# A change to a kernel

A Trainium2 kernel in raw Bass. Each change is traced through the code before it is run; then its result is given, and at the end why.

## The inputs

From the reference program:

~~~python
kernel_name = 'mk_decoder_preln_d2_seqx_r4_3afa53'
~~~

The reference program's inputs, by name, type and shape:

~~~text
x: float32 [8, 512, 256]
ctx_1024: float32 [8, 512, 256]
mask_Bx1x1xS2_if1: int32 [8, 1, 1, 512]
L0_attn_weight_qkv: float32 [256, 768]
L0_attn_out_w: float32 [256, 256]
L0_attn_out_b: float32 [256]
L0_xattn_Wq: float32 [256, 16]
L0_xattn_bq: float32 [16]
L0_xattn_Wout: float32 [256, 256]
L0_xattn_bout: float32 [256]
L0_ffn_Wg: float32 [256, 32]
L0_ffn_W1: float32 [32, 256, 128]
L0_ffn_W2: float32 [32, 128, 256]
L0_ffn_W3: float32 [32, 256, 128]
L0_ffn_Ws1: float32 [256, 256]
L0_ffn_Ws2: float32 [256, 256]
L0_ffn_Ws3: float32 [256, 256]
L1_attn_A: float32 [256]
L1_attn_BC: float32 [256, 256]
L1_xattn_Wv: float32 [16, 16]
L1_xattn_Wk: float32 [16, 16]
L1_xattn_Wq: float32 [16, 16]
L1_xattn_Wo: float32 [256, 256]
L1_xattn_bo: float32 [256]
L1_ffn_wg: float32 [64, 256]
L1_ffn_shared_w1: float32 [1536, 256]
L1_ffn_shared_w2: float32 [256, 768]
L1_ffn_expert_w1: float32 [64, 1536, 256]
L1_ffn_expert_w2: float32 [64, 256, 768]
~~~

## The kernel

This version passes the check below. Parts that the changes do not touch are left out, as marked.

~~~python
from contextlib import ExitStack
import numpy as np
import concourse.bass as bass
from concourse import mybir
from concourse.alu_op_type import AluOpType as ALU
F32 = mybir.dt.float32
F16 = mybir.dt.float16
BF16 = mybir.dt.bfloat16
I32 = mybir.dt.int32
U32 = mybir.dt.uint32
ACT = mybir.ActivationFunctionType
AX = mybir.AxisListType
P = 128
B, S, D = 8, 512, 256
NT = B * S // P
TB = S // P
DC = D // P
PLACES = 160
# ... lines 19 to 27 left out
class Kit:
    def __init__(self, nc, ctx, prefix):
        self.nc, self.ctx, self.prefix = nc, ctx, prefix
    def sb(self, name, shape, dtype=F32):
        return self.ctx.enter_context(self.nc.sbuf_tensor(self.prefix + name, shape, dtype))
    def ps(self, name, shape, dtype=F32):
        return self.ctx.enter_context(self.nc.psum_tensor(self.prefix + name, shape, dtype))
# ... lines 35 to 51 left out
class Norm:
# ... lines 53 to 61 left out
    def spread(self, dve, nth):
        nc, half_diff, var = self.nc, self.half_diff, self.var
        ts = bass.ds(nth * self.tiles, self.tiles)
# ... lines 65 to 74 left out
    def root(self, dve, nth):
        dve.wait_ge(self.dev_ready, nth + 1)
        dve.sem_inc(self.passed, 1)
        chain = Chain(dve, self.chained)
        chain.turn(nth * self.LINKS + self.LINKS - 1)
        chain.link(self.nc.vector.reciprocal(self.rstd[:, bass.ds(nth * self.tiles, self.tiles)], self.dev[:]))
# ... lines 81 to 83 left out
def mix_attention(nc, ctx, x, ident, ident_bf, stats, mean, rstd, x_in, x_loaded, w_qkv, out_wT, out_b, zero, zero_ready, meanwhile):
    with ExitStack() as own:
# ... lines 86 to 105 left out
        turned = k.ps("turned", [P, 2, S])
        proj = k.ps("proj", [P, 2, S])
        score = k.ps("score", [P, 2, S])
        outp = k.ps("outp", [P, 2, S])
# ... lines 110 to 122 left out
        with nc.Block() as block:
            @block.sync
            def _(sp):
# ... lines 126 to 136 left out
                for n in range(TURNS):
                    sp.wait_ge(x_loaded[n], 16)
                    sp.sem_inc(x_ready, 1)
# ... lines 140 to 157 left out
            def _(pe):
                pe.sem_inc(batch_done, 2)
                pe.wait_ge(ident_done, 2)
                pe.wait_ge(w_ready, 1)
                with pe.Fori(0, TURNS) as i:
# ... lines 163 to 214 left out
                    for sl in range(2):
# ... lines 216 to 226 left out
                        pe.sem_inc(batch_done, 1)
            @block.scalar
            def _(act):
                act.sem_inc(turned_free, 2)
                act.sem_inc(score_free, 2)
# ... lines 232 to 258 left out
            def _(dve):
                def sums(n):
                    dve.wait_ge(x_ready, n + 1)
                    dve.sem_inc(norm.passed, 1)
# ... lines 263 to 265 left out
                def normed(n):
# ... lines 267 to 269 left out
                    for sl in range(2):
                        b = n * 2 + sl
                        for j in range(TB):
                            t = b * TB + j
                            for half, cols in enumerate((slice(0, 4, 3), slice(1, 3))):
                                last = nc.vector.tensor_scalar(
                                    xn[:, sl, j, half * P:(half + 1) * P].rearrange("p (a c) -> p a c", a=2),
                                    x[:, t, :].rearrange("p (a c) -> p a c", a=4)[:, cols, :],
                                    mean[:, bass.ds(t, 1)], rstd[:, bass.ds(t, 1)], ALU.subtract, ALU.mult)
                            last.then_inc(xn_ready, 1)
                dve.sem_inc(proj_free, 2)
                dve.sem_inc(out_free, 2)
# ... lines 282 to 360 left out
def mix_correlation(nc, ctx, x, ident, stats, mean, rstd, given, h_dram, c_dram, at_end):
    with ExitStack() as own:
# ... lines 363 to 366 left out
        TOP = int(2 * np.log(S))
# ... lines 368 to 391 left out
        tp = k.ps("tp", [P, 4, S])
        acc = k.ps("acc", [P, 2, S])
        misc = k.ps("misc", [P, 2, S])
# ... lines 395 to 406 left out
        with nc.Block() as block:
            @block.sync
            def _(sp):
# ... lines 410 to 415 left out
                sp.dma_start(h_skew[:], bass.AP(tensor=h_dram.tensor, offset=0, ap=[[2 * S + 1, P], [1, S]])).then_inc(h_back, 16)
# ... lines 417 to 419 left out
                for j in range(TB):
                    sp.dma_start(hankel[:, j, :], bass.AP(tensor=c_dram.tensor, offset=j * P, ap=[[1, P], [1, S + 1]]))\
# ... lines 422 to 581 left out
        self.first, self.last = self.static and b == 0, self.static and b == B - 1
# ... lines 583 to 591 left out
def mix_heads(nc, ctx, x, ident, ident_bf, stats, mean, rstd, ctx_in, mask_in, w_vT, w_kT, w_qT, w_oT, b_o, part_rows, mask_dram,
              outputs, gathered, place, decay_in, w_bc, earlier):
    with ExitStack() as own:
# ... lines 595 to 634 left out
        hid = xT
# ... lines 636 to 639 left out
        wide = k.ps("wide", [P, 2, 2, S])
        slim = k.ps("slim", [P, 3, S])
        pv = k.ps("pv", [P, S])
# ... lines 643 to 660 left out
        TOP = place.shape[2]
# ... lines 662 to 768 left out
        with nc.Block() as block:
# ... lines 770 to 837 left out
            def _(pool):
# ... lines 839 to 845 left out
                def gathers(r, first, last):
                    for m in range(first, last):
                        n, j = m // TB, m % TB
                        wait(pool, gathered[j], (r * TOP + n) * 16)
                        nc.gpsimd.indirect_dma_start(out=x[:, r * TB + j, :], out_offset=None, in_=outputs[:, :],
                                                     in_offset=bass.IndirectOffsetOnAxis(ap=place[:, r * TB + j, n:n + 1], axis=0),
                                                     compute_op=ALU.add).then_inc(gathered[j], 16)
                def gathered_rows(r, tiles):
                    for j in tiles:
                        wait(pool, gathered[j], r * TOP * 16)
                        for n in range(TOP):
                            nc.gpsimd.indirect_dma_start(out=row(r, j, n), out_offset=None, in_=outputs[:, :],
                                                         in_offset=bass.IndirectOffsetOnAxis(ap=place[:, r * TB + j, n:n + 1], axis=0))\
# ... lines 859 to 890 left out
                pool.sem_inc(passed, 1)
# ... lines 892 to 920 left out
            def _(pe):
# ... lines 922 to 999 left out
                def combine(r, item, at):
# ... lines 1001 to 1004 left out
                    else:
                        pe.wait_ge(rec_loaded, 32)
                        pe.wait_ge(scanned, r * DC + DC)
                        for j in range(2):
                            tile = (2 * item[2] + j) * P
                            for c in range(DC):
                                last = nc.tensor.matmul(wide[:, at, 0, j * D:(j + 1) * D], hid[:, c, tile:tile + P], wbc[:, c, :],
# ... lines 1012 to 1057 left out
                pe.sem_inc(pv_done, TB)
# ... lines 1059 to 1081 left out
            def _(act):
                act.sem_inc(pv_free, 1)
# ... lines 1084 to 1154 left out
            def _(dve):
                def normed(bt):
                    for j in range(TB):
                        t = bt.b * TB + j
                        nc.vector.tensor_scalar(xn[:, j, :], x[:, t, :], mean[:, bass.ds(t, 1)], rstd[:, bass.ds(t, 1)],
# ... lines 1160 to 1196 left out
                def finish(b, n, uses, at):
# ... lines 1198 to 1200 left out
                    xs = x[:, bass.ds(b * TB + 2 * (n - 1), 2), :].rearrange("p j n -> p (j n)")
# ... lines 1202 to 1222 left out
                def gathered_sums(r, pair):
                    for j in (2 * pair, 2 * pair + 1):
                        dve.wait_ge(gathered[j], (r + 1) * (16 * TOP))
                    dve.sem_inc(passed, 1)
                    sums(r * TB + 2 * pair, 2)
                def mean_of(t, n, count):
                    ts, h, vs = bass.ds(t, n), half_diff[:, 0:n], var[:, 0:n]
# ... lines 1230 to 1234 left out
                def var_of(t, n):
                    ts, h, vs = bass.ds(t, n), half_diff[:, 0:n], var[:, 0:n]
# ... lines 1237 to 1239 left out
                def root_of(t, n, nth):
                    dve.wait_ge(dev_ready, nth + 1)
                    dve.sem_inc(passed, 1)
                    chain.link(nc.vector.reciprocal(rstd[:, bass.ds(t, n)], dev[:, 0:n]))
                def rec_norm(r, pair):
                    if pair == 0:
                        wait(dve, turned_ready, (r - 1) * 2 + 2)
                    for j in (2 * pair, 2 * pair + 1):
                        t = r * TB + j
                        nc.vector.tensor_scalar(xn[:, j, :], x[:, t, :], mean[:, bass.ds(t, 1)], rstd[:, bass.ds(t, 1)],
                                                ALU.subtract, ALU.mult).then_inc(rec_normed, 1)
                def combine(r, item, uses, at):
# ... lines 1252 to 1254 left out
                    if item[0] == "rtp":
                        c = item[2]
                        nc.vector.tensor_tensor_scan(hid[:, c, :], decay[:, c:c + 1].to_broadcast([P, S]), wide[:, at, 0, :], 0.0,
                                                     ALU.mult, ALU.add).then_inc(scanned, 1)
                    else:
                        xs = x[:, bass.ds(r * TB + 2 * item[2], 2), :].rearrange("p j n -> p (j n)")
                        nc.vector.tensor_tensor(xs, xs, wide[:, at, 0, :], ALU.add).then_inc(rec_added, 1)
                def added_sums(r, pair):
                    dve.wait_ge(rec_added, r * 2 + pair + 1)
                    dve.sem_inc(passed, 1)
# ... lines 1265 to 1291 left out
                                mean_of(2 * TB, TB, 20)
                                var_of(2 * TB, TB)
                                root_of(2 * TB, TB, 4)
                            if bt.combines:
                                if (g, n) in NORM_AT:
                                    rec_norm(r2, NORM_AT.index((g, n)))
                                if (g, n) in REC_AT:
                                    item = REC_AT[g, n]
                                    combine(r2, item, wide_use(bt, item), wide_slot(bt, item))
                                if (g, n) in ADDED_AT:
                                    added_sums(r2, ADDED_AT.index((g, n)))
                                if (g, n) in SUMS_AT and bt.gathers:
                                    gathered_sums(r3, SUMS_AT.index((g, n)))
                                many = 2 * TB if bt.gathers else TB
                                if (g, n) == CHAIN_AT[0]:
                                    mean_of(r2 * TB, many, bt.b * 8 + 28 if bt.gathers else 8 * B)
                                if (g, n) == CHAIN_AT[1]:
                                    var_of(r2 * TB, many)
                                if (g, n) == (NG - 1, NSTEP - 1):
                                    root_of(r2 * TB, many, bt.b + 5)
                    if bt.first:
                        assert chain.n == BEFORE_LOOP
                def norm_all(t, n, count, nth):
                    mean_of(t, n, count)
                    var_of(t, n)
                    root_of(t, n, nth)
                BEFORE_LOOP = 6 * LINKS
                add_rows(0)
                for at, item in enumerate(BEFORE):
                    if item == ("rtp", 0, 0):
                        norm_all(0, TB, 4, 0)
                        for pair in range(2):
                            rec_norm(0, pair)
                    if item == ("prep", 0, 1):
                        for pair in range(2):
                            added_sums(0, pair)
                        norm_all(0, TB, 8, 1)
                        normed(Batch(0, 0))
                        add_rows(1)
                    if item == ("rtp", 1, 0):
                        norm_all(TB, TB, 12, 2)
                        for pair in range(2):
                            rec_norm(1, pair)
                    if item == ("energy", 0, 1, 0):
                        for pair in range(2):
                            added_sums(1, pair)
                        norm_all(TB, TB, 16, 3)
                    if item[0] == "energy":
                        maxima(item[2], item[3], at, at % 2)
                    elif item[0] == "prep" and item[2] in (2, 3):
                        residue(0, item[2] - 2, at, at % 2)
                    elif item[0] != "prep":
                        combine(item[1], item, at, at % 2)
                    if item == ("energy", 0, 1, 1):
                        rows(0, 0, 0, 0, 0)
                all_batches(dve, batch)
                turn(B * NG, 1, NG - 1, SLIM_END, SLIM_END % 3)
                for n in range(1, NFIN):
                    finish(B - 1, n, WIDE_END + n, (WIDE_END + n) % 2)
                dve.wait_ge(turned, B * NG)
                dve.wait_ge(stats_done, NT)
def softmax_scores(nc, dve, chain, logits, nmax, total, exp_ready, exp_go):
    n = logits.shape[2]
    chain.link(nc.vector.tensor_reduce(nmax[:], logits[:], AX.X, ALU.max))
    nc.vector.tensor_tensor(logits[:], logits[:], nmax[:].unsqueeze(2).to_broadcast([P, NT, n]), ALU.subtract).then_inc(exp_go, 1)
    dve.wait_ge(exp_ready, 1)
    chain.link(nc.vector.tensor_reduce(total[:], logits[:], AX.X, ALU.add))
    chain.link(nc.vector.reciprocal(total[:], total[:]))
    chain.link(nc.vector.tensor_tensor(logits[:], logits[:], total[:].unsqueeze(2).to_broadcast([P, NT, n]), ALU.mult))
def mix_experts_routed(nc, ctx, x, ident, stats, mean, rstd, w_gate, w_in, w_out, rows_out, x_loaded, outputs, place, earlier):
    with ExitStack() as own:
        k = Kit(nc, own, "mr_")
        s = Kit(nc, ctx, "mr_")
        E, TOP, CAP, F = 32, 4, 2048, 128
        T = B * S
# ... lines 1367 to 1373 stand in the diff
        w1 = k.sb("w1", [P, E, DC, 2 * F])
        w2 = k.sb("w2", [P, E, D])
        w_loaded = s.sem("w_loaded")
        with ExitStack() as own2:
            k2 = Kit(nc, own2, "mr_s_")
            PAD, TAKEN = -2.0, -1.0
            SLOTS, ONES, GROUP = 4, 3, 2 * TB
            LAG_W, X_SLOTS = 2, 4
            BIG = 65536.0
            xg = k2.sb("xg", [P, SLOTS, TB, D + E])
            xT = k2.sb("xT", [P, X_SLOTS, DC, S])
            wg = k2.sb("wg", [P, DC, E])
            sw1 = k2.sb("sw1", [P, NS, DC, 2 * F])
            sw2 = k2.sb("sw2", [P, NS, D])
            act_out = k2.sb("act_out", [P, NS, S])
            hid = k2.sb("hid", [P, NS, S])
            gates = k2.sb("gates", [P, TB, E])
            nmax = k2.sb("nmax", [P, TB])
            total = k2.sb("total", [P, TB])
            padded = k2.sb("padded", [P, TB, E + 8])
            left = k2.sb("left", [P, TB, E + 8])
            top = k2.sb("top", [P, TB, 8])
            chosen = k2.sb("chosen", [P, TB, E])
            before = k2.sb("before", [P, TB + 1, E])
            rank = k2.sb("rank", [P, TB, E])
            first_row = k2.sb("first_row", [P, E])
            ranked_rows = k2.sb("ranked_rows", [P, NT, E])
            top_rows = k2.sb("top_rows", [P, GROUP, 8])
            row_f = k2.sb("row_f", [P, GROUP, TOP])
            tile_i = k2.sb("tile_i", [P, GROUP, TOP], I32)
            tile_f = k2.sb("tile_f", [P, NT, TOP])
            lane_f = k2.sb("lane_f", [P, NT, TOP])
            number = k2.sb("number", [P, NT])
            less_number = k2.sb("less_number", [P, NT])
            lanes = k2.sb("lanes", [P, P])
            tile_nos = k2.sb("tile_nos", [P, TILES])
            at_lane = k2.sb("at_lane", [P, ONES, TOP, P])
            at_tile = k2.sb("at_tile", [P, ONES, TOP, TILES])
            tri = k2.sb("tri", [P, P])
            ones = k2.sb("ones", [P, P])
            tile_no = k2.sb("tile_no", [P, 2])
            count_i = k2.sb("count_i", [P, E], I32)
            count = k2.sb("count", [P, E])
            tiles = k2.sb("tiles", [P, E])
            ends = k2.sb("ends", [P, E])
            past = k2.sb("past", [P, 2, E])
            table = k2.sb("table", [P, 2])
            tp = k2.ps("tp", [P, S])
            lp = k2.ps("lp", [P, S])
            hp = k2.ps("hp", [P, NS, 2, S])
            yp = k2.ps("yp", [P, 2, S])
            logit = lp[:, 0:TB * E].rearrange("p (j e) -> p j e", e=E)
            ranks = lp[:, TB * E:2 * TB * E].rearrange("p (j e) -> p j e", e=E)
            counts = lp[:, 2 * TB * E:2 * TB * E + E]
            turned_list = lp[:, 2 * TB * E + E:2 * TB * E + E + TILES]
            norm = Norm(nc, own2, ctx, "mr_", stats, mean, rstd, NT)
            wg_loaded, loaded, made, chained = s.sem("wg_loaded"), s.sem("sh_loaded"), s.sem("made"), s.sem("chained")
            rows_ready, tp_full, xT_ready, lp_full = s.sem("rows_ready"), s.sem("tp_full"), s.sem("xT_ready"), s.sem("lp_full")
            exp_go, exp_ready, top_done = s.sem("exp_go"), s.sem("exp_ready"), s.sem("top_done")
            sel_ready, rank_full, ranked = s.sem("sel_ready"), s.sem("rank_full"), s.sem("ranked")
            gated, lanes_ready, lane_off, lane_numbered = s.sem("gated"), s.sem("lanes_ready"), s.sem("lane_off"), s.sem("lane_numbered")
            lane_squared, lane_even, numbered = s.sem("lane_squared"), s.sem("lane_even"), s.sem("numbered")
            tile_made, listed, tokens_ready = s.sem("tile_made"), s.sem("listed"), s.sem("tokens_ready")
            stored = [s.sem(f"rows_stored{j}") for j in range(SLOTS)]
            h_full, silu_done, h_free = s.sem("sh_h_full"), s.sem("sh_silu_done"), s.sem("sh_h_free")
            y_full, y_free = s.sem("sh_y_full"), s.sem("sh_y_free")
            counted, tabled, table_turned = s.sem("counted"), s.sem("tabled"), s.sem("table_turned")
            with nc.Block() as block:
                @block.sync
                def _(sp):
                    sp.dma_start(wg[:], w_gate.rearrange("(c p) n -> p c n", p=P)).then_inc(wg_loaded, 16)
                    for n in range(NS):
                        sp.dma_start(sw1[:, n].rearrange("p c n -> p (c n)"), w_in[E + n]).then_inc(loaded, 16)
                        sp.dma_start(sw2[:, n, :], w_out[E + n]).then_inc(loaded, 16)
                    earlier.clear(sp)
# ... lines 1449 to 1461 left out
                def _(pool):
# ... lines 1463 to 1466 left out
                    for t, pattern, base, by_row in ((tile_no, [[P, 2]], -LAG_O, 1), (number, [[P, NT]], 0, 1),
# ... lines 1468 to 1481 left out
                def _(pe):
# ... lines 1483 to 1498 left out
                    def first(b, n, half):
                        if b and half == 0:
                            pe.wait_ge(h_free, (b - 1) * NS + n + 1)
                        for c in range(DC):
                            last = nc.tensor.matmul(hp[:, n, half, :], sw1[:, n, c, half * F:(half + 1) * F], xT[:, b % X_SLOTS, c, :],
# ... lines 1504 to 1512 left out
                    def second(b):
# ... lines 1514 to 1516 left out
                        for j in range(TB):
                            for n in range(NS):
                                last = nc.tensor.matmul(yp[:, j // 2, (j % 2) * D:(j % 2 + 1) * D],
                                                        hid[:, n, j * P:(j + 1) * P], sw2[:, n, :], start=(n == 0), stop=(n == NS - 1))
# ... lines 1521 to 1568 left out
                def _(act):
# ... lines 1570 to 1573 left out
                    def silu(b, n):
                        act.wait_ge(h_full, b * NS + n + 1)
                        nc.scalar.activation(act_out[:, n, :], hp[:, n, 0, :], ACT.Silu).then_inc(silu_done, 1)
# ... lines 1577 to 1605 left out
                def _(dve):
# ... lines 1607 to 1619 left out
                    def choice(b):
# ... lines 1621 to 1639 left out
                        dve.sem_inc(sel_ready, 1)
# ... lines 1641 to 1664 left out
                            nc.vector.tensor_tensor(at_lane[:, t % ONES], lanes[:].unsqueeze(1).to_broadcast([P, TOP, P]),
                                                    lane_f[:, t, :].unsqueeze(2).to_broadcast([P, TOP, P]), ALU.is_equal).then_inc(lane_even, 1)
                        nc.vector.tensor_tensor(at_tile[:, t % ONES], tile_nos[:].unsqueeze(1).to_broadcast([P, TOP, TILES]),
                                                tile_f[:, t, :].unsqueeze(2).to_broadcast([P, TOP, TILES]), ALU.is_equal).then_inc(tile_made, 1)
                    def hiddens(b, n):
                        dve.wait_ge(silu_done, b * NS + n + 1)
                        nc.vector.tensor_tensor(hid[:, n, :], act_out[:, n, :], hp[:, n, 1, :], ALU.mult).then_inc(h_free, 1)
                    def add(b):
                        dve.wait_ge(y_full, b + 1)
                        for m in range(2):
                            xs = x[:, b * TB + 2 * m:b * TB + 2 * m + 2, :].rearrange("p j n -> p (j n)")
                            last = nc.vector.tensor_tensor(xs, xs, yp[:, m, :], ALU.add)
                        last.then_inc(y_free, 1)
                    def first_rows():
                        dve.wait_ge(counted, 1)
                        chain.link(nc.vector.tensor_scalar(count[:], counts, float(CAP), None, ALU.min))
                        chain.link(nc.vector.tensor_scalar(count_i[:], count[:], float(P - 1), None, ALU.add))
                        chain.link(nc.vector.tensor_scalar(count_i[:], count_i[:], 7, None, ALU.arith_shift_right))
                        chain.link(nc.vector.tensor_copy(tiles[:], count_i[:]))
                        chain.link(nc.vector.tensor_tensor_scan(ends[:], ones[:, 0:E], tiles[:], 0.0, ALU.mult, ALU.add))
                        chain.link(nc.vector.tensor_tensor(first_row[:], ends[:], tiles[:], ALU.subtract))
                        chain.link(nc.vector.tensor_scalar(first_row[:], first_row[:], float(P), None, ALU.mult))
                    def table_of_tiles():
                        of_tile = [P, 2, E]
                        chain.link(nc.vector.tensor_tensor(past[:], tile_no[:].unsqueeze(2).to_broadcast(of_tile),
                                                           ends[:].unsqueeze(1).to_broadcast(of_tile), ALU.is_ge))
                        chain.link(nc.vector.tensor_reduce(table[:], past[:], AX.X, ALU.add))
                        chain.link(nc.vector.tensor_scalar(table[:], table[:], float(E - 1), None, ALU.min))
                        dve.sem_inc(tabled, 1)
                    norm.vector(dve, 0)
                    chain.tick(nc.vector.memset(padded[:], PAD))
                    chain.tick(nc.vector.memset(before[:], 0.0))
                    rows(0)
                    rows(1)
                    chain.wait()
                    dve.wait_ge(made, 6)
                    for b in range(B):
                        exponents(b)
                        if b + 2 < B:
                            rows(b + 2)
                        choice(b)
                        if b > LAG_W:
                            add(b - LAG_W - 1)
                        if b >= LAG_W:
                            for n in range(NS):
                                hiddens(b - LAG_W, n)
                        ranking(b)
                    first_rows()
                    for w in range(B - LAG_W, B - 1):
                        add(w - 1)
                        if w == B - LAG_W:
                            placing(0)
                        for n in range(NS):
                            hiddens(w, n)
                    for t in range(NT):
                        if t and t % GROUP == 0:
                            placing(t // GROUP)
                        tiles_of(t)
                        if t == 4:
                            add(B - 2)
                        if t in (6, 8):
                            hiddens(B - 1, (t - 6) // 2)
                        if t == 13:
                            add(B - 1)
                            table_of_tiles()
                    dve.wait_ge(table_turned, 1)
                    for dst, lag in ((expert_y, LAG_Y), (expert_o, LAG_O)):
                        chain.tick(nc.vector.tensor_copy(dst[:], tp[0:1, LAG_O - lag:LAG_O - lag + dst.shape[1]]))
                    dve.wait_ge(listed, NT)
                    nc.vector.tensor_copy(token[:], turned_list).then_inc(tokens_ready, 1)
                    chain.wait()
                    dve.wait_ge(y_free, B)
                    dve.wait_ge(tokens_ready, 1)
        with ExitStack() as own2:
# ... lines 1739 to 1751 stand in the diff
            hp_full, silu_done, hid_ready = s.sem("hp_full"), s.sem("silu_done"), s.sem("hid_ready")
            yp_full, y_ready, w_ready = s.sem("yp_full"), s.sem("y_ready"), s.sem("w_ready")
            LOOPS = TILES // UNROLL
            with nc.Block() as block:
                @block.gpsimd
                def _(pool):
                    for n in range(TILES):
                        if n >= UNROLL:
                            pool.wait_ge(y_ready, n - UNROLL + 1 + 2)
                        nc.gpsimd.indirect_dma_start(out=xt[:, n % UNROLL, :], out_offset=None, in_=rows_out[:, :],
                                                     in_offset=bass.IndirectOffsetOnAxis(ap=token[:, n:n + 1], axis=0))\
                            .then_inc(x_loaded[n % UNROLL], 16)
                @block.sync
                def _(sp):
                    def store(n, u):
                        sp.wait_ge(y_ready, n + 1 + 2)
                        sp.dma_start(outputs[bass.ds((n + 1) * P, P), :], y[:, u, :]).then_inc(y_stored[u], 16)
                    def steps(i, first):
                        for u in range(UNROLL):
                            if not (first and u < LAG_S):
                                store(i * UNROLL + u - LAG_S, (u - LAG_S) % UNROLL)
                    for u in range(UNROLL):
                        sp.sem_inc(y_stored[u], 16)
                    steps(0, True)
                    with sp.Fori(1, LOOPS) as i:
                        steps(i, False)
                    for u in range(UNROLL - LAG_S, UNROLL):
                        store((LOOPS - 1) * UNROLL + u, u)
                    for u in range(UNROLL):
                        sp.wait_ge(y_stored[u], LOOPS * 16 + 16)
                @block.tensor
                def _(pe):
                    regs_y = [pe.alloc_register(f"expert_y{u}") for u in range(UNROLL)]
                    def steps(i, first, last_ones):
                        for u in range(UNROLL):
                            n = i * UNROLL + u
                            if not last_ones:
                                pe.wait_ge(x_loaded[u], i * 16 + 16)
                                for c in range(DC):
                                    last = nc.tensor.transpose(xp[:, u % 2, c * P:(c + 1) * P], xt[:, u, c * P:(c + 1) * P], ident[:])
                                last.then_inc(xp_full, 1)
                            if not (first and u < LAG_Y) and not (last_ones and u > LAG_Y - 1):
                                e, v = pe.snap(regs_y[u], min_val=0, max_val=E - 1), (u - LAG_Y) % 2
                                pe.wait_ge(hid_ready, n - LAG_Y + 1)
                                pe.wait_ge(y_ready, n - LAG_Y + 1)
# ... lines 1797 to 1810 stand in the diff
                    pe.load(regs_y, expert_y[0:1, 0:UNROLL])
                    steps(0, True, False)
                    with pe.Fori(1, LOOPS) as i:
                        steps(i, False, False)
                    steps(LOOPS, False, True)
                @block.scalar
                def _(act):
                    def steps(i, first, last_ones):
                        for u in range(UNROLL):
                            n = i * UNROLL + u
                            if not last_ones:
                                act.wait_ge(xp_full, n + 1)
# ... lines 1823 to 1829 stand in the diff
                    with act.Fori(1, LOOPS) as i:
                        steps(i, False, False)
                    steps(LOOPS, False, True)
                @block.vector
                def _(dve):
                    dve.sem_inc(y_ready, 2)
                    regs = [dve.alloc_register(f"expert{u}") for u in range(UNROLL + LAG_O + AHEAD)]
                    def weights(reg, slot):
                        e = dve.snap(reg, min_val=0, max_val=E - 1)
                        nc.vector.tensor_copy(w_now[:, slot].rearrange("p c n -> p (c n)"),
                                              w1[:, bass.ds(e, 1)].rearrange("p a c n -> p (a c n)")).then_inc(w_ready, 1)
                    def steps(i, first, last_ones):
                        now = regs[0:UNROLL] if last_ones else regs
                        dve.load(now, expert_o[0:1, bass.ds(i * UNROLL, len(now))])
                        for u in range(UNROLL):
                            n = i * UNROLL + u
                            if not (first and u < LAG_O) and not (last_ones and u > LAG_O - 1):
                                v = (u - LAG_O) % UNROLL
                                dve.wait_ge(yp_full, n - LAG_O + 1)
                                dve.wait_ge(y_stored[v], i * 16 + (16 if u >= LAG_O else 0))
                                e = dve.snap(regs[u], min_val=0, max_val=E - 1)
                                nc.vector.tensor_scalar(y[:, v, :], yp[:, v % 2, 0:D], xt[:, v, bass.ds(e + D, 1)], None, ALU.mult)\
# ... lines 1852 to 1861 stand in the diff
                    with dve.Fori(1, LOOPS) as i:
                        steps(i, False, False)
                    steps(LOOPS, False, True)
GATHERED = 4
def experts_in_turn(eng, n, one):
    one(0, 0, 0, True, False)
    with eng.Fori(0, n // GATHERED - 1) as i:
        for m in range(1, GATHERED + 1):
            one(i * GATHERED + m, m % GATHERED, i + m // GATHERED, False, False)
    for m in range(1, GATHERED):
        one(n - GATHERED + m, m, n // GATHERED - 1, False, m == GATHERED - 1)
def mix_experts_sparse(nc, ctx, x, ident, stats, mean, rstd, w_gate, w_exp, sw_in, sw_out, rows, out):
    with ExitStack() as own:
        k = Kit(nc, own, "me_")
        s = Kit(nc, ctx, "me_")
        E, TOP, CAP, F = 64, 8, PLACES, 768
        T = B * S
        FC = F // P
        HALF = NT // 2
        TH = T // 2
        TAIL = CAP - P
        ROUNDS = CAP // 8
        HIDS = 8
        passed = s.sem("passed")
        lists = k.sb("lists", [P, CAP])
        index_a = k.sb("index_a", [P, E], I32)
        index_b = k.sb("index_b", [P, E // GATHERED], I32)
        tails = k.sb("tails", [TAIL, E], I32)
        w1 = k.sb("w1", [P, 2, DC, 2 * F])
        w2_first = k.sb("w2_first", [P, 2, FC, D])
        xa = k.sb("xa", [P, GATHERED, D + E])
        xb = k.sb("xb", [P, D + E])
        now_a = k.sb("now_a", [P, GATHERED, 1], I32)
        now_b = k.sb("now_b", [P, 1], I32)
        w1_loaded = [s.sem("w1_loaded0"), s.sem("w1_loaded1")]
        w2_loaded = [s.sem(f"w2_loaded{n}") for n in range(GATHERED)]
        g_loaded = [s.sem(f"g_loaded{n}") for n in range(GATHERED)]
        b_loaded = s.sem("b_loaded")
        index_ready, y_stored = s.sem("index_ready"), s.sem("y_stored")
        THIRD = DC * 2 * F // 3
        def load_w1(sp, e, place, n):
            one = w_exp[bass.ds(e, 1)].rearrange("a p n -> p (a n)")
            cols = slice(n * THIRD, (n + 1) * THIRD)
            sp.dma_start(w1[:, place % 2].rearrange("p c n -> p (c n)")[:, cols], one[:, cols]).then_inc(w1_loaded[place % 2], 16)
        def load_w2(sp, e, place, w2_of):
            one = w_exp[bass.ds(e, 1)].rearrange("a p n -> p (a n)")
            sp.dma_start(w2_of.rearrange("p c n -> p (c n)"), one[:, DC * 2 * F:]).then_inc(w2_loaded[place], 16)
        def take(pool, now, index, count):
            nc.gpsimd.tensor_copy(now, index).then_inc(index_ready, 1)
            pool.wait_ge(index_ready, count)
            pool.sem_inc(passed, 1)
        def gather(pool, e, sl, count):
            take(pool, now_a[:, sl, :], index_a[:, bass.ds(e, 1)], count)
            nc.gpsimd.indirect_dma_start(out=xa[:, sl, :], out_offset=None, in_=rows[:, :],
                                         in_offset=bass.IndirectOffsetOnAxis(ap=now_a[:, sl, :], axis=0)).then_inc(g_loaded[sl], 16)
        def gather_tails(pool, turn, count):
            take(pool, now_b[:], index_b[:, bass.ds(turn, 1)], count)
            nc.gpsimd.indirect_dma_start(out=xb[:], out_offset=None, in_=rows[:, :],
                                         in_offset=bass.IndirectOffsetOnAxis(ap=now_b[:], axis=0)).then_inc(b_loaded, 16)
        with ExitStack() as own2:
            k2 = Kit(nc, own2, "me_r_")
            xnT = k2.sb("xnT", [P, DC, T])
            xn = k2.sb("xn", [P, 2, TB, D])
            wg = k2.sb("wg", [P, DC, E])
            sw1 = k2.sb("sw1", [P, DC, 2 * F])
            sw2 = k2.sb("sw2", [P, FC, D])
            half_diff = k2.sb("half_diff", [P, NT])
            var = k2.sb("var", [P, NT])
            dev = k2.sb("dev", [P, NT])
            gates = k2.sb("gates", [P, NT, E])
            left = k2.sb("left", [P, NT, E])
            sel = k2.sb("sel", [P, HALF, 2, E])
            key, count = left[:].rearrange("p t e -> p (t e)"), sel[:].rearrange("p t a e -> p (t a e)")
            top = k2.sb("top", [P, NT, 8])
            nmax = k2.sb("nmax", [P, NT])
# ... lines 1937 to 1941 left out
            before = k2.sb("before", [P, 1])
            order = k2.sb("order", [P, TH])
            zero = k2.sb("zero", [P, D + E])
            act_out = k2.sb("act_out", [P, 2, S])
            up_out = k2.sb("up_out", [P, 2, S])
            hid = k2.sb("hid", [P, HIDS, S])
# ... lines 1948 to 1950 left out
            ring = k2.ps("ring", [P, 2, S])
            hp = k2.ps("hp", [P, 2, 2, S])
            yp = k2.ps("yp", [P, 2, S])
# ... lines 1954 to 1959 left out
            h_full, h_out, hid_ready = s.sem("sh_h_full"), s.sem("sh_h_out"), s.sem("sh_hid_ready")
# ... lines 1961 to 1971 left out
            with nc.Block() as block:
# ... lines 1973 to 1999 left out
                def _(pool):
# ... lines 2001 to 2004 left out
                    pool.sem_inc(hid_ready, 2)
                    for u in range(B * FC):
# ... lines 2007 to 2009 left out
                        nc.gpsimd.tensor_tensor(hid[:, u % HIDS, :], act_out[:, u % 2, :], up_out[:, u % 2, :], ALU.mult)\
                            .then_inc(hid_ready, 1)
# ... lines 2012 to 2019 left out
                def _(pe):
# ... lines 2021 to 2040 left out
                    def first(b, f):
                        u = b * FC + f
                        pe.wait_ge(h_out, u + 1)
                        for half in range(2):
                            for c in range(DC):
                                at = half * F + f * P
                                last = nc.tensor.matmul(hp[:, u % 2, half, :], sw1[:, c, at:at + P], xnT[:, c, b * S:(b + 1) * S],
                                                        start=(c == 0), stop=(c == DC - 1))
                        last.then_inc(h_full, 1)
                    def second(b):
                        pe.wait_ge(hid_ready, b * FC + FC + 2)
                        pe.wait_ge(y_free, b + 1)
                        for j in range(TB):
                            for f in range(FC):
                                last = nc.tensor.matmul(yp[:, j // 2, (j % 2) * D:(j % 2 + 1) * D],
                                                        hid[:, (b * FC + f) % HIDS, j * P:(j + 1) * P], sw2[:, f, :],
# ... lines 2057 to 2090 left out
                def _(act):
                    def swish(u):
                        act.wait_ge(h_full, u + 1)
                        act.wait_ge(hid_ready, u + 1)
                        nc.scalar.activation(act_out[:, u % 2, :], hp[:, u % 2, 1, :], ACT.Silu)
                        nc.scalar.activation(up_out[:, u % 2, :], hp[:, u % 2, 0, :], ACT.Copy).then_inc(h_out, 1)
                    act.sem_inc(h_out, 2)
# ... lines 2098 to 2112 left out
                def _(dve):
                    dve.sem_inc(y_free, 1)
# ... lines 2115 to 2147 left out
                    def add(b):
                        dve.wait_ge(y_full, b + 1)
                        for m in range(2):
                            xs = x[:, b * TB + 2 * m:b * TB + 2 * m + 2, :].rearrange("p j n -> p (j n)")
                            last = nc.vector.tensor_tensor(xs, xs, yp[:, m, :], ALU.add)
                        last.then_inc(x_ready, 1)
                        dve.wait_ge(x_ready, b + 1)
                        dve.sem_inc(y_free, 1)
# ... lines 2156 to 2167 left out
                    dve.sem_inc(sel_ready, 1)
# ... lines 2169 to 2194 left out
                    def places():
# ... lines 2196 to 2203 left out
                        dve.sem_inc(lists_flipped, 1)
# ... lines 2205 to 2207 left out
                    def indices():
# ... lines 2209 to 2220 left out
                        dve.sem_inc(lists_indexed, 1)
# ... lines 2222 to 2236 left out
        act_out = k.sb("act_out", [P, 2, CAP])
        hid = k.sb("hid", [P, 2, FC, CAP])
# ... lines 2239 to 2241 left out
        xp = k.ps("xp", [P, S])
        hp = k.ps("hp", [P, 3, S])
        op = k.ps("op", [P, 2, S])
        tp = k.ps("tp", [P, S])
        xp_full, xp_free = s.sem("xp_full"), s.sem("xp_free")
        h_full, silu_done, h_free = s.sem("h_full"), s.sem("silu_done"), s.sem("h_free")
# ... lines 2248 to 2253 left out
        with nc.Block() as block:
# ... lines 2255 to 2269 left out
            def _(pool):
                def scatter(src, index):
                    nc.gpsimd.indirect_dma_start(out=out[:, :], out_offset=bass.IndirectOffsetOnAxis(ap=index, axis=0),
                                                 in_=src, in_offset=None, compute_op=ALU.add).then_inc(added, 16)
                def rows_again(e, place, count):
                    pool.wait_ge(weighed, e + 3)
                    pool.sem_inc(passed, 1)
                    gather(pool, e + GATHERED, place, count)
                def pair(i, k, first, last):
# ... lines 2279 to 2292 left out
                    pool.sem_inc(pairs_landed, 1)
                    for a in range(2):
                        for now, index in ((then_a, index_a), (then_b, tails)):
                            count = count + 1
                            take(pool, now[:, a, :], index[:, bass.ds(e + a, 1)], count)
                    pool.wait_ge(weighed, e + 1 + 3)
                    pool.sem_inc(passed, 1)
                    pool.wait_ge(tails_out, i * 2 + k + 2)
                    pool.sem_inc(passed, 1)
                    for a in range(2):
                        if a == 1:
                            pool.wait_ge(added, e * 32 + 32)
                            pool.sem_inc(passed, 1)
# ... lines 2306 to 2310 left out
                pool.sem_inc(pairs_landed, 1)
# ... lines 2312 to 2317 left out
            def _(pe):
# ... lines 2319 to 2328 left out
                def tails(pair, place):
                    pe.wait_ge(tails_out, pair + 1)
                    for r in range(FC // 2):
                        for a in range(2):
                            for odd in range(2):
                                f = 2 * r + odd
                                last = nc.tensor.matmul(tp[quad(2 * a + odd), 0:D], hid[:, a, f, P:CAP], w2[place - 1 + a][:, f, :],
                                                        start=(r == 0), stop=(r == FC // 2 - 1), skip_group_check=True)
                    last.then_inc(tails_full, 1)
                def one(e, place, t, first, last_one):
# ... lines 2339 to 2341 left out
                    for f in range(FC):
                        at = e * FC + f
                        pe.wait_ge(h_free, at + 1)
                        for half in range(2):
                            for c in range(DC):
                                cols = slice(half * F + f * P, half * F + (f + 1) * P)
                                last = nc.tensor.matmul(hp[:, f % 3, half * CAP:(half + 1) * CAP], w1[:, sl, c, cols], xgT[:, sl, c, :],
# ... lines 2349 to 2352 left out
                    for f in range(FC):
                        pe.wait_ge(h_free, e * FC + f + 1 + 3)
                        last = nc.tensor.matmul(op[:, sl, 0:D], hid[:, sl, f, 0:P], w2[place][:, f, :], start=(f == 0), stop=(f == FC - 1))
# ... lines 2356 to 2363 left out
            def _(act):
                def one(e, place, t, first, last_one):
                    for f in range(FC):
# ... lines 2367 to 2369 left out
                        nc.scalar.activation(act_out[:, f % 2, :], hp[:, f % 3, CAP:2 * CAP], ACT.Silu).then_inc(silu_done, 1)
                experts_in_turn(act, E, one)
            @block.vector
            def _(dve):
                dve.sem_inc(xp_free, 1)
                dve.sem_inc(h_free, 3)
                dve.sem_inc(weighed, 2)
                dve.sem_inc(tails_out, 1)
# ... lines 2378 to 2382 left out
                def weigh(e, place, pair):
                    dve.wait_ge(o_full, e + 1)
                    dve.wait_ge(pairs_landed, pair + 1)
                    nc.vector.tensor_scalar(oa[:, place, :], op[:, place % 2, 0:D], xa[:, place, bass.ds(e + D, 1)], None, ALU.mult)\
                        .then_inc(weighed, 1)
                def weigh_tails(e, pair, place, odd):
# ... lines 2389 to 2393 left out
                    for a in range(2):
                        rows_of, gate = ob[quad(place + a), :], gates_b[quad(place + a), bass.ds(e + a, 1)]
# ... lines 2396 to 2401 left out
                def one(e, place, t, first, last_one):
                    sl = place % 2
                    for f in range(FC):
                        dve.wait_ge(silu_done, e * FC + f + 1)
                        nc.vector.tensor_tensor(hid[:, sl, f, :], act_out[:, f % 2, :], hp[:, f % 3, 0:CAP], ALU.mult).then_inc(h_free, 1)
# ... lines 2407 to 2410 left out
                        if f == 4 and place == 0:
# ... lines 2412 to 2415 left out
                            dve.sem_inc(xb_free, 1)
# ... lines 2417 to 2423 left out
def program(nc, a, out):
# ... lines 2425 to 2429 left out
    with Phase() as ctx:
# ... lines 2431 to 2440 left out
        first, second = Phase(), Phase()
# ... lines 2442 to 2457 left out
        with ExitStack() as routed:
            TOP = 4
# ... lines 2460 to 2505 left out
~~~

## The check

Each version is built for the chip and then run in the instruction-level simulator with its race detector on. The run must end, and the outputs must be finite and agree with the reference within bounds. A version can fail by a data race, a semaphore race, a deadlock, NaN or inf, wrong values, a read of memory that it has not written, or a refusal by the build. The simulator fills memory that was never written with NaN and refuses most reads of bytes that still belong to an earlier tile.

## Change 1, to the kernel above

~~~diff
--- before.py
+++ after.py
@@ -1367,7 +1367,7 @@
         NS = w_in.shape[0] - E
         TILES = T * TOP // P + E
         UNROLL = 8
-        LAG_H, LAG_Y, LAG_O, LAG_S = 1, 3, 4, 5
+        LAG_H, LAG_M, LAG_Y, LAG_O, LAG_S = 1, 2, 4, 5, 6
         expert_y = k.sb("expert_y", [1, TILES + 2 * UNROLL], I32)
         expert_o = k.sb("expert_o", [1, TILES + 2 * UNROLL], I32)
         token = k.sb("token", [P, TILES], I32)
@@ -1739,13 +1739,13 @@
             k2 = Kit(nc, own2, "mr_e_")
             xt = k2.sb("xt", [P, UNROLL, D + E])
             xtT = k2.sb("xtT", [P, 2, DC, P])
-            act_out = k2.sb("act_out", [P, 2, F])
+            act_out = k2.sb("act_out", [P, 4, F])
             W_SLOTS, AHEAD = 4, 1
             w_now = k2.sb("w_now", [P, W_SLOTS, DC, 2 * F])
             hid = k2.sb("hid", [P, 4, P])
             y = k2.sb("y", [P, UNROLL, D])
             xp = k2.ps("xp", [P, 2, S])
-            hp = k2.ps("hp", [P, 2, S])
+            hp = k2.ps("hp", [P, 4, S])
             yp = k2.ps("yp", [P, 2, S])
             y_stored = [s.sem(f"y_stored{j}") for j in range(UNROLL)]
             xp_full, xt_ready = s.sem("xp_full"), s.sem("xt_ready")
@@ -1797,14 +1797,14 @@
                                 nc.tensor.matmul(yp[:, v, 0:D], hid[:, (u - LAG_Y) % 4, :], w2[:, bass.ds(e, 1), :].rearrange("p a n -> p (a n)"),
                                                  start=True, stop=True).then_inc(yp_full, 1)
                             if not (first and u < LAG_H) and not (last_ones and u > LAG_H - 1):
-                                v = (u - LAG_H) % 2
+                                v = (u - LAG_H) % 4
                                 pe.wait_ge(xt_ready, n)
                                 pe.wait_ge(w_ready, n)
                                 for half in range(2):
                                     for c in range(DC):
                                         last = nc.tensor.matmul(hp[:, v, half * P:(half + 1) * P],
                                                                 w_now[:, (u - LAG_H) % W_SLOTS, c, half * F:(half + 1) * F],
-                                                                xtT[:, v, c, :], start=(c == 0), stop=(c == DC - 1))
+                                                                xtT[:, v % 2, c, :], start=(c == 0), stop=(c == DC - 1))
                                 last.then_inc(hp_full, 1)
                         if not last_ones:
                             pe.load(regs_y, expert_y[0:1, bass.ds(i * UNROLL + UNROLL, UNROLL)])
@@ -1823,7 +1823,7 @@
                                 nc.scalar.activation(xtT[:, u % 2].rearrange("p c n -> p (c n)"), xp[:, u % 2, 0:D], ACT.Copy)\
                                     .then_inc(xt_ready, 1)
                             if not (first and u < 1) and not (last_ones and u > 0):
-                                v = (u - 1) % 2
+                                v = (u - 1) % 4
                                 act.wait_ge(hp_full, n)
                                 nc.scalar.activation(act_out[:, v, :], hp[:, v, 0:P], ACT.Silu).then_inc(silu_done, 1)
                     steps(0, True, False)
@@ -1852,10 +1852,10 @@
                                     .then_inc(y_ready, 1)
                             if not last_ones:
                                 weights(regs[u + LAG_O + AHEAD], (u + AHEAD) % W_SLOTS)
-                            if not (first and u < LAG_H) and not (last_ones and u > LAG_H - 1):
-                                v = (u - LAG_H) % 2
-                                dve.wait_ge(silu_done, n)
-                                nc.vector.tensor_tensor(hid[:, (u - LAG_H) % 4, :], act_out[:, v, :], hp[:, v, P:2 * P], ALU.mult).then_inc(hid_ready, 1)
+                            if not (first and u < LAG_M) and not (last_ones and u > LAG_M - 1):
+                                v = (u - LAG_M) % 4
+                                dve.wait_ge(silu_done, n - LAG_M + 1)
+                                nc.vector.tensor_tensor(hid[:, v, :], act_out[:, v, :], hp[:, v, P:2 * P], ALU.mult).then_inc(hid_ready, 1)
                     dve.load(regs[0:1], expert_o[0:1, LAG_O:LAG_O + 1])
                     weights(regs[0], 0)
                     steps(0, True, False)
~~~

### Trace

1. Hunks in order.
- Lags become H=1, M=2 (new), Y=4, O=5, S=6. These set wait counts, the `expert_y`/`expert_o` offset, the iota base `-LAG_O`, the DVE register count and the store lag.
- `act_out` goes from 2 to 4 slots. `hp` goes from 2 to 4 PSUM banks.
- PE: the hp slot becomes `(u - LAG_H) % 4`, with `xtT` indexed by `v % 2`.
- ACT: the Silu slot becomes `(u - 1) % 4`.
- DVE: the product moves from lag 1 to lag 2, waiting `silu_done >= n - LAG_M + 1`, with `v = (u - 2) % 4` for all three operands.

2. Space. Each [S] fp32 row is 2 KiB, one bank. `xp` 2 + `hp` 4 + `yp` 2 = 8 banks, which is all of PSUM. The preceding `own2` scope also holds 8: `tp` 1, `lp` 1, `hp` NS*2 = 4 (NS is 2 by `hiddens(B - 1, (t - 6) // 2)` for t 6 and 8), `yp` 2. That scope has closed, and the same 8 were available to it. `act_out` grows by 1 KiB per partition. This scope holds about 32 KiB, while in the earlier scope `xg` plus `xT` alone took 34 KiB. Space fits.

3. Are the two extra banks still in use by the earlier scope? By allocation order the old `yp` banks are now the new `yp`. Their last reader is `add(B-1)`, and the DVE ends with `dve.wait_ge(y_free, B)` before the block closes.

4. Tables. TILES = 4096*4/128 + 32 = 160, LOOPS = 20, and both arrays are 176 long. The iota base is -5, so tp column c holds the expert of tile c-5. `expert_o` copies from column 0, so entry n is tile n-5. `expert_y` copies from column 1, so entry n is tile n-4, matching LAG_Y. The highest column is 177, of the 256 that two columns of 128 tile numbers give; the transpose into `tp` is left out. DVE registers number 8+5+1 = 14. At i=19 the load covers entries 152..165, and in the tail 160..167. Weights use regs[u+6], entry n+6, tile n+1, with top index 7+6 = 13. The preload `expert_o[LAG_O]` is tile 0, slot 0. All in range and correctly aligned.

5. PE step n, hp reuse. The matmul for tile n-1 writes bank (n-1)%4, last used by tile n-5. Does anything make it wait for readers of n-5? Earlier in the same step stands `pe.wait_ge(hid_ready, n - LAG_Y + 1)`, count n-3, so the product of tile n-4 is complete, and n-5 with it. That product itself waited for Silu, so both readers are finished.
- n=1..3: no wait, tiles 0..2, fresh banks. n=4: tile 3, bank 3, fresh. n=5: tile 4, bank 0, waits for hid_ready 2; tile 0 is released.
- n=160: tile 159, bank (0-1)%4 = 3 = 159%4, waits for 157 products, and tile 155 is among them.

Static u agrees with the tile number modulo 4 because 8 is a multiple of 4.

6. Bank conflicts. Two engines in one bank × quadrant at once collide, two reads included, as the Trainium skill's PSUM page says. In bank m the PE writes, ACT reads after `hp_full`, and the DVE reads after `silu_done`; the PE returns only after `hid_ready`. In `yp` the PE writes tile n-4 after `y_ready >= n-3`; the initial 2 makes that tiles 0..n-6 finished, and n-6 is the same bank's last tile. In `xp`, tile n replaces n-2, and step n-1 waited `xt_ready >= n-1`, so n-2 was copied. Each bank is serialized.

7. `act_out`. Silu of tile n-1 overwrites slot (n-1)%4, holding n-5. ACT has no wait on the DVE of its own. Is the chain enough? `act.wait_ge(hp_full, n)` is met by matmul n-1, issued after the PE saw hid_ready n-3, which includes the DVE read of n-5. The transitive order holds.

8. `xtT`. ACT writes tile n into n%2 over tile n-2. The step before waited `hp_full >= n-1`, so matmul n-2 is complete. The PE reads `v % 2`, (n-1)%2, where tile n-1 lies, after `xt_ready >= n`. Slot parity matches.

9. `w_now` is where the later product could hurt, since the old `silu_done` wait also released the weight slots. At step n the DVE copies tile n+1 into (n+1)%4, over tile n-3, before this step's product wait. The preceding step n-1 waited `silu_done >= n-2`, so tile n-3's Silu is done and hence its hp matmuls.
- n=3: slot 0 takes tile 4; step 2 waited silu_done 1, covering tile 0.
- n=159: tile 160 over 156; step 158 waited 157, covering tile 156.

The margin is exactly zero tiles but sufficient.

10. `hid`. The product of tile n-2 overwrites slot of n-6. Earlier in step n the DVE waited `yp_full >= n-4`, so yp of tile n-5 and all earlier ones are done. First reuse n=6: waits yp_full 2, tile 0 read. The PE reads (u-4)%4, tile n-4, same slot convention. Operands: `act_out` in SBUF and `hp` in PSUM, a single PSUM tensor input, legal. The tail handles u<2, tiles 158 and 159.

11. `y` and stores. Tile n-5 goes in slot (u-5)%8. For u=5, i=0 it waits 16, the initial count. For u=0, i=1 it is tile 3, slot 3, waits 16, no prior store. For u=5, i=1 it is tile 8, slot 0, waits 32: initial plus one store. At most one store per slot is outstanding, so no other increment can fill the wait. The loop stores up to 152+7-6 = 153; the tail range(2, 8) gives 154..159. Each slot gets 20 stores, matching 20*16+16.

12. Gather reuse. Tile m in `xt` waits `y_ready >= m-5`, meaning tile m-8 is scaled; its transpose came earlier. Gate column `xt[:, v, e + D]` with v = (n-5)%8 is still tile n-5's.

13. Deadlock? PE step n needs the product n-4 (DVE step n-2), y n-6 (DVE step n-1), weights n-1 (DVE step n-2), and xt n-1 (ACT step n-1). DVE step n needs yp n-5 (PE step n-1) and silu n-2 (ACT step n-1, PE step n-1). ACT step n needs the transposes n, which follow only the `x_loaded` wait in PE step n, and hp n-1. Gather n needs DVE step n-3. Every edge goes to an earlier step or an earlier place in the step. Tail: PE u<4, DVE u<5 drain tiles 156..159 and 155..159. No cycle.

14. Weighing. The riskiest new access is the weight copy over `w_now` with the product at lag 2; it closes at `dve.wait_ge(silu_done, n - LAG_M + 1)` of the preceding step. The hp and `act_out` reuse closes at the PE's `hid_ready` wait. What remains open is one more DVE register and unseen table lines. The forecast is that the version passes.

Verdict before the run: it passes the check (chance of passing: 93 in 100).

### Result

The version passed the check.

## Why change 1 passed

A near version failed with a data race:

~~~text
PsumBankConflict: PSUM bank conflict (core 0): Activation READ(mr_e_hp) and the earlier PE WRITE(mr_e_hp) both use PSUM bank 2, partitions 0-31, and nothing orders them: the earlier instruction is PE instruction #1147 and engine Activation is only synchronized with PE instructions through #1141.
Prior Instruction I-4496 :  PE Matmult out=[dt.float32@mr_e_hp_set+384:[[1024, 128], [1, 128]]] in=[dt.float32@mr_e_xtT_set+384:[[512, 128], [1, 128]], dt.float32@mr_e_w_now_set+896:[[2048, 128], [1, 128]]] start_tensor_calc=False stop_tensor_calc=True tile_size=(128, 128) tile_position=(0, 0)  update:S[mr_hp_full]++1
[cut]
~~~

From that version to this one (the hunks that bear on the fault; 5 others are left out):

~~~diff
--- before.py
+++ after.py
@@ -1746,6 +1746,6 @@
             y = k2.sb("y", [P, UNROLL, D])
             xp = k2.ps("xp", [P, 2, S])
-            hp = k2.ps("hp", [P, 2, S]).rearrange("p m (v n) -> p (m v) n", v=2)
-            yp = k2.ps("yp", [P, 4, S])
+            hp = k2.ps("hp", [P, 4, S])
+            yp = k2.ps("yp", [P, 2, S])
             y_stored = [s.sem(f"y_stored{j}") for j in range(UNROLL)]
             xp_full, xt_ready = s.sem("xp_full"), s.sem("xt_ready")
~~~

The place that decides is the PE running ahead of Silu. With lags of 2 and 4, the PE's printed waits do not hold the matmul of tile n-1 for the Silu or product of tile n-2, so both tiles can be live in `hp` together.

`hp = k2.ps("hp", [P, 4, S])` makes this safe. A [S] row of fp32 is 2 KiB, so slots n-1 and n-2 lie in different banks. A bank returns after four tiles, and `pe.wait_ge(hid_ready, n - LAG_Y + 1)` then shows tile n-5's readers done.

The near version put four slots in two banks with `rearrange("p m (v n) -> p (m v) n", v=2)`, 256 columns each. The message's write at +384 is slot 1, second half, in bank 2 beside slot 0. `act.wait_ge(hp_full, n)` covers the matmuls only through the tile that ACT reads, not the next tile's. The reader is likely the Silu of tile 0 in slot 0: Activation is synchronized through #1141, and #1147 ends the next slot's matmuls.

The deciding rule, that two engines may not use one bank and quadrant unordered even at disjoint columns, comes from the message and the Trainium skill's PSUM page. On a chip that page gives `PSUM_COLLISION`; not run here.

The trace in hindsight. The forecast was right. Steps 2, 5 and 6 decide it: one bank per slot, and bank reuse released by `hid_ready` at n-3, with tile n-5 finished. Step 6 names the bank × quadrant rule that the near version broke; step 14 ranks the weight copy above it, though its count in step 9 is sound.

Step 4 is false at "The highest column is 177": `expert_y` has 160 + 16 = 176 entries from column 1, so the highest column is 176. Its transpose rests on left-out lines. NS = 2 in step 2 is inferred from the `hiddens` calls.

The pass settles the open table and register doubts for the simulator.

To carry over. When a change lets the PE run further ahead by adding PSUM slots, check that each slot in flight has its own 2 KiB bank, and that the wait before a bank's reuse covers its last readers; slots at disjoint columns of one bank still conflict where two engines use one quadrant of it unordered.
